# A change to a kernel

A Trainium2 kernel in raw Bass. Each change is traced through the code before it is run; then its result is given, and at the end why.

## The inputs

From the reference program:

~~~python
kernel_name = 'mk_adaln_d1_jaxref_r4_9f0040'
_drawn_inputs = setup_inputs
def setup_inputs(seed: int=0):
    np.random.seed(seed)
    _w = jnp.asarray
    def _L0_attn_setup():
        import jax, jax.numpy as jnp
        import numpy as np
        D_INNER = 256
        STATE = 16
        DT_RANK = 64
        def _combine(carry, nxt):
            a1, b1 = carry
            a2, b2 = nxt
            return (a1 * a2, a2 * b1 + b2)
        key = jax.random.key(seed)
        k_u, k_x, k_dt, k_b = jax.random.split(key, 4)
        u = jax.random.normal(k_u, (2, 512, D_INNER), dtype=jnp.float32)
        A_log = jnp.broadcast_to(jnp.log(jnp.arange(1, STATE + 1, dtype=jnp.float32))[None, :], (D_INNER, STATE))
        W_x = jax.random.normal(k_x, (DT_RANK + 2 * STATE, D_INNER), dtype=jnp.float32) * 0.02
        W_dt = jax.random.normal(k_dt, (D_INNER, DT_RANK), dtype=jnp.float32) * 0.02
        dt_init = jnp.exp(jax.random.uniform(k_b, (D_INNER,), dtype=jnp.float32) * (np.log(0.1) - np.log(0.001)) + np.log(0.001))
        b_dt = dt_init + jnp.log(-jnp.expm1(-dt_init))
        D_param = jnp.ones((D_INNER,), dtype=jnp.float32)
        return {'u': u, 'A_log': A_log, 'W_x': W_x, 'W_dt': W_dt, 'b_dt': b_dt, 'D_param': D_param}
    _L0_attn_in = _L0_attn_setup()
    def _L0_ffn_setup():
        import jax, jax.numpy as jnp
        import numpy as np
        TOP_K = 2
        key = jax.random.key(seed)
        k1, k2, k3 = jax.random.split(key, 3)
        B, S, H, E = (4, 512, 256, 8)
        hidden_states = jax.random.normal(k1, (B, S, H), dtype=jnp.float32)
        Wg = jax.random.normal(k2, (H, E), dtype=jnp.float32) * H ** (-0.5)
        We = jax.random.normal(k3, (E, H, H), dtype=jnp.float32) * H ** (-0.5)
        be = jnp.zeros((E, H), dtype=jnp.float32)
        return {'hidden_states': hidden_states, 'Wg': Wg, 'We': We, 'be': be}
    _L0_ffn_in = _L0_ffn_setup()
    _L0_c = _w((lambda *s: np.random.randn(*s).astype(np.float32) * 0.05)(8, 256))
    _L0_wmod = _w((lambda *s: np.random.randn(*s).astype(np.float32) * 0.05)(256, 6 * 256) * 256 ** (-0.5))
    _d = {'L0_attn_u': _L0_attn_in['u'], 'L0_attn_A_log': _L0_attn_in['A_log'], 'L0_attn_W_x': _L0_attn_in['W_x'], 'L0_attn_W_dt': _L0_attn_in['W_dt'], 'L0_attn_b_dt': _L0_attn_in['b_dt'], 'L0_attn_D_param': _L0_attn_in['D_param'], 'L0_ffn_Wg': _L0_ffn_in['Wg'], 'L0_ffn_We': _L0_ffn_in['We'], 'L0_ffn_be': _L0_ffn_in['be'], 'L0_c': _L0_c, 'L0_wmod': _L0_wmod}
    _x0 = _d['L0_attn_u']
    _d['L0_attn_u'] = jax.random.normal(jax.random.fold_in(jax.random.key(seed), 1), (8, 1024, 256), dtype=_x0.dtype)
    del _x0
    return _d
def setup_inputs(seed=0):
    import zlib
    import numpy as np
    out = dict(_drawn_inputs(seed))
    spreads = {'L0_attn_D_param': (1.0, 0.2), 'L0_ffn_be': (0.0, 0.448)}
    factors = {'L0_attn_A_log': 8.0, 'L0_attn_W_x': 5.976, 'L0_attn_W_dt': 8.0, 'L0_attn_b_dt': 7.774}
    for name, (base, spread) in spreads.items():
        noise = np.random.default_rng([zlib.crc32(name.encode()), seed]).standard_normal(out[name].shape)
        drawn = base * np.exp(spread * noise) if base else spread * noise
        out[name] = jnp.asarray(drawn.astype(out[name].dtype))
    for name, factor in factors.items():
        out[name] = (out[name] * factor).astype(out[name].dtype)
    return out
~~~

## The kernel

This version passes the check below. Lines that stand in the diff are not repeated here, as marked.

~~~python
from contextlib import ExitStack
import concourse.bass as bass
from concourse import mybir
ALU = mybir.AluOpType
ACT = mybir.ActivationFunctionType
AX = mybir.AxisListType
F32 = mybir.dt.float32
F32R = mybir.dt.float32r
NB, L, D, N, R, E = 8, 1024, 256, 16, 64, 8
P, BLK, CH = 128, 8, 512
EPS = 1e-5
SEM_MAX = 1500
class Queue:
    def __init__(self, ctx, nc, name):
        self.ctx, self.nc, self.name = ctx, nc, name
        self.items, self.n, self.k, self.sem = [], SEM_MAX, 0, None
    def do(self, fn, *after):
        if self.n >= SEM_MAX:
            self.sem = self.ctx.enter_context(self.nc.semaphore(f"{self.name}{self.k}"))
            self.k, self.n = self.k + 1, 0
        self.n += 1
        self.items.append((fn, after, self.sem, 1))
        return (self.sem, self.n)
    def dma(self, dst, src, sem, count, *after):
        self.items.append((lambda e: e.dma_start(dst, src), after, sem, 16))
        return (sem, 16 * count)
    def issue(self, eng):
        seen = {}
        for fn, after, sem, by in self.items:
            for s, v in after:
                if seen.get(id(s), 0) < v:
                    eng.wait_ge(s, v)
                    seen[id(s)] = v
            if fn is not None:
                fn(eng).then_inc(sem, by)
def adaln_block(nc, x, A_log, WxT, WdtT, b_dt, D_par, Wg, We, be, cT, wmod, out):
    with ExitStack() as ctx:
        def sb(name, shape, dt=F32):
            return ctx.enter_context(nc.sbuf_tensor(name, shape, dt))
        def sem(name):
# ... lines 41 to 47 stand in the diff
        h2T = sb("h2T", [P, 2, L])
        dt = sb("dt", [P, 2, L])
        dtu = sb("dtu", [P, 2, L])
        rows = sb("rows", [R + E, L])
        dtr, gT = rows[0:R], rows[R:R + E]
        S = sb("S", [P, 2, L], F32R)
        Cr = sb("Cr", [P, N, L])
        av = sb("av", [P, 3, CH])
        h = sb("h", [P, 4, L])
        sp_t = sb("sp_t", [P, 3, CH])
        identf = sb("identf", [P, P])
        selE = sb("selE", [P, 2 * N])
        sel = sb("sel", [P, 2 * N], F32R)
        wx = sb("wx", [P, 2, P])
        wrow = sb("wrow", [R + E, D])
        wdt, beb = wrow[0:R], wrow[R:R + E]
        we = sb("we", [P, 2, E, D])
        wg = sb("wg", [P, 2, E])
        wm = Cr[:, 0:3].rearrange("p n l -> p (n l)").rearrange("p (k m) -> p k m", k=2)
        cc = sb("cc", [P, 4, 2, NB])
        An = sb("An", [P, 3, 2, N])
        bd = sb("bd", [P, 2])
        Dp = sb("Dp", [P, 2])
        md = sb("md", [P, 6, 2, NB])
        mt = sb("mt", [P, 2, 2, NB])
        Dga = sb("Dga", [P, 2, NB])
        gbw = sb("gbw", [NB, 3, D])
        gbr = sb("gbr", [P, D])
        dga = sb("dga", [P, 2, 2, P])
        st = sb("st", [P, 2, BLK, 6])
        mv = sb("mv", [P, 2, BLK, 2])
        rs = sb("rs", [P, 2, 3, BLK])
        mhalf = sb("mhalf", [P, BLK])
        ga_t = sb("ga_t", [P, 7, BLK, E])
        gs = sb("gs", [P, 10, BLK])
        iw = sb("iw", [P, BLK, E])
        acc = sb("acc", [P, 2, D])
        s_x = [sem(f"s_x{i}") for i in range(3)]
        s_o = [sem(f"s_o{i}") for i in range(3)]
        s_w = sem("s_w")
        nw = 0
        def loadw(dst, src):
            nonlocal nw
            nw += 1
            return sp.dma(dst, src, s_w, nw)
        def load_x(b, *after):
            return sp.dma(X[:, b % 3], x[b].rearrange("(k p) d -> p k d", p=P), s_x[b % 3], b // 3 + 1, *after)
        ev_x = {0: load_x(0)}
        loadw(cc[:, 0], cT.rearrange("(k p) b -> p k b", p=P))
        loadw(wm, wmod.rearrange("(k p) m -> p k m", p=P))
        loadw(An[:, 0], A_log.rearrange("(k p) n -> p k n", p=P))
        loadw(bd[:], b_dt)
        loadw(Dp[:], D_par)
        wxv = WxT.rearrange("(k p) e -> p k e", p=P)
        loadw(wx[:, :, 0:96], wxv)
        loadw(wx[:, :, 96:128], wxv[:, :, 64:96])
        loadw(wdt, WdtT)
        loadw(wg[:], Wg.rearrange("(k p) e -> p k e", p=P))
        loadw(beb, be)
        loadw(we[:, 0], We[:, 0:P].rearrange("e p d -> p e d"))
        ev_w = loadw(we[:, 1], We[:, P:2 * P].rearrange("e p d -> p e d"))
        ev_x[1] = load_x(1)
        e = pool.do(lambda g: g.memset(identf[:], 0.0))
        ev_id = pool.do(lambda g: g.affine_select(out=identf[:], in_=identf[:], compare_op=ALU.not_equal, fill=1.0,
                                                  base=0, pattern=[[-1, P]], channel_multiplier=1), e)
        e = pool.do(lambda g: g.memset(selE[:], 0.0))
        for off in (64, 96):
            e = pool.do(lambda g, off=off: g.affine_select(out=selE[:], in_=selE[:], compare_op=ALU.not_equal,
                                                           fill=1.0, base=-off, pattern=[[-1, 2 * N]],
                                                           channel_multiplier=1), e)
        ev_sel = act.do(lambda g: g.activation(sel[:], selE[:], ACT.Copy), e)
        pool.do(lambda g: g.memset(mhalf[:], -0.5))
        for k in range(E):
            ev_c = pool.do(lambda g, k=k: g.memset(iw[:, :, k:k + 1], float(E - k)))
        e = act.do(lambda g: g.activation(An[:, 1], An[:, 0], ACT.Exp), ev_w)
        ev_A = dve.do(lambda g: g.tensor_scalar(An[:, 2], An[:, 1], -1.0, None, ALU.mult), e)
        e = act.do(lambda g: g.activation(cc[:, 1], cc[:, 0], ACT.Exp, scale=-1.0), ev_w)
        e = dve.do(lambda g: g.tensor_scalar(cc[:, 2], cc[:, 1], 1.0, None, ALU.add), e)
        e = dve.do(lambda g: g.reciprocal(cc[:, 3], cc[:, 2]), e)
        e = dve.do(lambda g: g.tensor_tensor(cc[:, 1], cc[:, 0], cc[:, 3], ALU.mult), e)
        for m in range(12):
            for k in range(2):
                ev = pe.do(lambda g, m=m, k=k: g.matmul(ps[:, MB[0], m * NB:(m + 1) * NB], wm[:, k, m * P:(m + 1) * P],
                                                        cc[:, 1, k, :], start=(k == 0), stop=(k == 1)), ev_w, e)
# ... lines 132 to 138 stand in the diff
                                                    op0=ALU.mult, op1=ALU.max), e)
        e = dve.do(lambda g: g.tensor_scalar(mt[:, 1], mt[:, 0], 0.25, None, ALU.max), e)
        e = dve.do(lambda g: g.tensor_scalar(mt[:, 0], md[:, 2], 0.0, 2.0, ALU.is_ge, ALU.mult), e)
        e = dve.do(lambda g: g.scalar_tensor_tensor(out=md[:, 2], in0=mt[:, 0], scalar=-1.0, in1=mt[:, 1],
                                                    op0=ALU.add, op1=ALU.mult), e)
        ev_md = dve.do(lambda g: g.tensor_tensor(Dga[:], md[:, 2], Dp[:].unsqueeze(2).to_broadcast([P, 2, NB]),
                                                 ALU.mult), e)
        for k in range(2):
            ev_wm = e = pe.do(lambda g, k=k: g.matmul(ps[0:NB, MB[1], 0:D], cc[:, 1, k, :], wm[:, k, 5 * D:6 * D],
                                                      start=(k == 0), stop=(k == 1)), ev_cs)
        m_free[1] = e = dve.do(lambda g: g.tensor_copy(gbw[:, 2], ps[0:NB, MB[1], 0:D]), e)
        e = dve.do(lambda g: g.scalar_tensor_tensor(out=gbw[:, 0], in0=gbw[:, 2], scalar=-1.0, in1=gbw[:, 2],
                                                    op0=ALU.mult, op1=ALU.max), e)
        e = dve.do(lambda g: g.tensor_scalar(gbw[:, 1], gbw[:, 0], 0.25, None, ALU.max), e)
        e = dve.do(lambda g: g.tensor_scalar(gbw[:, 0], gbw[:, 2], 0.0, 2.0, ALU.is_ge, ALU.mult), e)
        ev_gb = dve.do(lambda g: g.scalar_tensor_tensor(out=gbw[:, 2], in0=gbw[:, 0], scalar=-1.0, in1=gbw[:, 1],
                                                        op0=ALU.add, op1=ALU.mult), e)
# ... lines 156 to 168 stand in the diff
            nonlocal free_xh
            w = which
            for k in range(BLK):
                dve.do(lambda g, k=k: g.bn_stats(st[:, w, k], src[:, k]), src_ready[k])
                yield
            for k in range(BLK):
# ... lines 175 to 183 stand in the diff
                ex.append(act.do(lambda g, k=k: g.activation(xh[:, k], src[:, k], ACT.Identity,
                                                             bias=rs[:, w, 2, k:k + 1], scale=rs[:, w, 1, k:k + 1]),
# ... lines 186 to 214 stand in the diff
                ev_dga[b][hf] = dve.do(lambda g, hf=hf: g.tensor_scalar(dga[:, w, hf], identf[:], md[:, 2, hf, b:b + 1],
                                                                        None, ALU.mult), ev_id, ev_md,
                                       *([free_dga[b - 2]] if b >= 2 else []))
# ... lines 218 to 230 stand in the diff
                           *([free_S[b - 2]] if b >= 2 else []))
                ev_S[b][c] = m_free[s] = dve.do(
                    lambda g, cs=cs, bank=bank: g.tensor_tensor(S[96:P, w, cs], ps[96:P, bank],
# ... lines 234 to 248 stand in the diff
                er2 = act.do(lambda g, bank=bank, cs=cs: g.activation(dt[:, hf, cs], ps[:, bank], ACT.Relu,
                                                                      bias=bd[:, hf:hf + 1]),
                             *([free_dt[hf]] if hf in free_dt else []))
                m_free[s] = er2
                yield
# ... lines 254 to 260 stand in the diff
                                                            in1=sp_t[:, 1], op0=ALU.mult, op1=ALU.add), e)
                e = dve.do(lambda g, cs=cs: g.tensor_tensor(dt[:, hf, cs], sp_t[:, 1], dt[:, hf, cs], ALU.add), e, er2)
                free_spt = ev_dt[b][hf, c] = e
# ... lines 264 to 300 stand in the diff
            def bc(i):
                return V[i].unsqueeze(2).to_broadcast([P, BLK, E])
            def top1(e, src, j, w1, w2, oh):
                e = dve.do(lambda g: g.tensor_reduce(V[j], T[src], AX.X, ALU.max), e)
                e = dve.do(lambda g: g.tensor_tensor(T[w1], T[src], bc(j), ALU.is_equal), e)
                e = dve.do(lambda g: g.tensor_tensor(T[w2], T[w1], iw[:], ALU.mult), e, ev_c)
                e = dve.do(lambda g: g.tensor_reduce(V[j + 1], T[w2], AX.X, ALU.max), e)
                return dve.do(lambda g: g.tensor_tensor(T[oh], T[w2], bc(j + 1), ALU.is_equal), e)
            e = dve.do(lambda g: g.tensor_reduce(V[0], lg, AX.X, ALU.max), e)
# ... lines 310 to 316 stand in the diff
            e = top1(e, 0, 3, 1, 2, 3)
            yield
            e = dve.do(lambda g: g.scalar_tensor_tensor(out=T[4], in0=T[3], scalar=-2.0, in1=T[0], op0=ALU.mult,
                                                        op1=ALU.add), e)
            e = top1(e, 4, 5, 1, 2, 5)
            yield
            e = dve.do(lambda g: g.tensor_tensor(T[1], T[3], T[5], ALU.add), e)
            e = dve.do(lambda g: g.tensor_tensor(V[7], V[3], V[5], ALU.add), e)
            e = dve.do(lambda g: g.reciprocal(V[8], V[7]), e)
            e = dve.do(lambda g: g.tensor_tensor(T[2], T[1], T[0], ALU.mult), e)
            eg = dve.do(lambda g: g.tensor_tensor(T[6], T[2], bc(8), ALU.mult), e, *([acc_free["g"]] if "g" in acc_free else []))
# ... lines 328 to 482 stand in the diff
        @block.sync
        def _(eng):
            sp.issue(eng)
        @block.gpsimd
        def _(eng):
            pool.issue(eng)
        @block.scalar
        def _(eng):
            eng.preload_act_table_set("natural_log_exp_and_others")
            act.issue(eng)
        @block.vector
        def _(eng):
            dve.issue(eng)
        @block.tensor
        def _(eng):
            pe.issue(eng)
def kernel(**inputs):
    import numpy as _np
    import concourse.bacc as _bacc
    from concourse import mybir as _mybir
    from concourse.bass_utils import run_bass_kernel_spmd as _run
    a = {k: _np.asarray(v) for k, v in inputs.items()}
    ins = {
        "x": a["L0_attn_u"],
        "A_log": a["L0_attn_A_log"],
        "WxT": a["L0_attn_W_x"].T,
        "WdtT": a["L0_attn_W_dt"].T,
        "b_dt": a["L0_attn_b_dt"].reshape(2, 128).T,
        "D_par": a["L0_attn_D_param"].reshape(2, 128).T,
        "Wg": a["L0_ffn_Wg"],
        "We": a["L0_ffn_We"],
        "be": a["L0_ffn_be"],
        "cT": a["L0_c"].T,
        "wmod": a["L0_wmod"],
    }
    nc = _bacc.Bacc("TRN2", target_bir_lowering=False, num_devices=1)
    arrays, args = {}, []
    for name, v in ins.items():
        v = _np.ascontiguousarray(v)
        arrays[f"in_{name}"] = v
        args.append(nc.dram_tensor(f"in_{name}", v.shape, _mybir.dt.from_np(v.dtype), kind="ExternalInput").ap())
    out = nc.dram_tensor("out_0", (NB, L, D), _mybir.dt.float32, kind="ExternalOutput").ap()
    adaln_block(nc, *args, out)
    r = _run(nc, [arrays], core_ids=[0])
    return r.results[0]["out_0"]
~~~

## The check

Each version is built for the chip and then run in the instruction-level simulator with its race detector on. The run must end, and the outputs must be finite and agree with the reference within bounds. A version can fail by a data race, a semaphore race, a deadlock, NaN or inf, wrong values, a read of memory that it has not written, or a refusal by the build. The simulator fills memory that was never written with NaN and refuses most reads of bytes that still belong to an earlier tile. The race detector takes semaphore waits and drains, with what follows from them, as order. Queue order serves between TensorE's matmuls and transposes, except in the row-tile case below; on another engine it does not order a compute instruction's write after an earlier compute instruction's read, whatever the distance. It also counts as data races, when nothing orders them, two engines on one PSUM bank and 32-partition quadrant, reads included; two matmuls from different row tiles of one tiling mode into one bank and quadrant; and two Pool instructions in which different Q7 cores both read or both write the same 16 partitions, the cores being counted from each operand's start partition. A wait on an engine's compute instruction covers its earlier compute instructions. Most reads of SBUF or PSUM bytes last written under another tensor's name are refused, padding included.

## Change 1, to the kernel above

~~~diff
--- before.py
+++ after.py
@@ -41,7 +41,7 @@
             return ctx.enter_context(nc.semaphore(name))
         pe, act, dve, pool, sp = (Queue(ctx, nc, q) for q in ("pe", "act", "dve", "pool", "sp"))
         ps = ctx.enter_context(nc.psum_tensor("ps", [P, 8, CH], F32))
-        BR, Y, FB, MB = (0, 1, 2), (3, 4), 5, (6, 7)
+        BR, Y, MB = (0, 1, 2), (3, 4), (5, 6, 7)
         X = sb("X", [P, 3, BLK, D])
         xh = sb("xh", [P, BLK, D])
         hT = sb("hT", [P, 2, 2, L])
@@ -132,7 +132,7 @@
         ev_cs = e
         mdf = md[:].rearrange("p j h b -> p (j h b)")
         e = dve.do(lambda g: g.tensor_copy(mdf, ps[:, MB[0], 0:96]), ev)
-        m_free = [e, e]
+        m_free = [e, e, e]
         for j in (1, 4):
             e = dve.do(lambda g, j=j: g.tensor_scalar(md[:, j], md[:, j], 1.0, None, ALU.add), e)
         e = dve.do(lambda g: g.scalar_tensor_tensor(out=mt[:, 0], in0=md[:, 2], scalar=-1.0, in1=md[:, 2],
@@ -156,13 +156,22 @@
         m_next = 0
         def take_m():
             nonlocal m_next
-            if m_free[m_next] is None:
-                m_next ^= 1
+            while m_free[m_next] is None:
+                m_next = (m_next + 1) % 3
             s = m_next
-            m_next ^= 1
+            m_next = (m_next + 1) % 3
             fr = m_free[s]
             m_free[s] = None
             return s, MB[s], fr
+        def get_m():
+            while sum(f is not None for f in m_free) < 2:
+                yield 1
+            return take_m()
+        held, now, UB = set(), 0, 2 * N * 2
+        def hold(what):
+            while what in held:
+                yield 1
+            held.add(what)
         ev_hT, ev_S, ev_dt, ev_dtu, ev_dga = {}, {}, {}, {}, {}
         free_S, free_dt, free_xh = {}, {}, None
         def norm(src_ready, which, b, src, dst, dst_free):
@@ -175,9 +184,10 @@
                 e = dve.do(lambda g, k=k: g.bn_aggr(mv[:, w, k], st[:, w, k]), (dve.sem, dve.n))
             e = dve.do(lambda g: g.tensor_scalar(rs[:, w, 0], mv[:, w, :, 1], EPS, None, ALU.add), e)
             e = pool.do(lambda g: g.tensor_tensor(rs[:, w, 1], rs[:, w, 0], mhalf[:], ALU.pow), e, ev_c)
-            yield
+            yield 4
             e = dve.do(lambda g: g.scalar_tensor_tensor(out=rs[:, w, 2], in0=mv[:, w, :, 0], scalar=-1.0,
                                                         in1=rs[:, w, 1], op0=ALU.mult, op1=ALU.mult), e)
+            yield from hold("xh")
             first = free_xh
             ex = []
             for k in range(BLK):
@@ -186,29 +196,34 @@
                                  e, *([first] if first else [])))
                 yield
             evs = {}
+            while which == 0 and b >= 2 and b - 2 not in free_hT:
+                yield 1
+            if which == 0 and b >= 2:
+                dst_free = [free_hT[b - 2]]
             for c in range(2):
                 for hf in range(2):
-                    s, bank, fr = take_m()
+                    s, bank, fr = yield from get_m()
                     for q in range(4):
                         k = 4 * c + q
                         e = pe.do(lambda g, k=k, q=q, hf=hf, bank=bank: g.transpose(
                             ps[:, bank, q * P:(q + 1) * P], xh[:, k, hf * P:(hf + 1) * P], identf[:]), ex[k], fr, ev_id)
                     free_xh = e
+                    yield 1
                     evs[hf, c] = m_free[s] = act.do(
                         lambda g, hf=hf, c=c, bank=bank: g.activation(
                             dst[:, hf, c * CH:(c + 1) * CH], ps[:, bank], ACT.Identity,
                             bias=md[:, 3 * w, hf, b:b + 1], scale=md[:, 3 * w + 1, hf, b:b + 1]),
                         e, ev_md, *dst_free)
                     yield
+            held.discard("xh")
+            yield 1
             return evs
         free_hT, free_dga, free_spt = {}, {}, None
         free_dtr, ev_dtr = {}, {}
         def prologue(b):
             w = b % 2
-            if b >= 1 and b + 1 < NB:
-                ev_x[b + 1] = load_x(b + 1, *([out_done[b - 2]] if b >= 2 else []))
             xs = X[:, b % 3]
-            evs = yield from norm([ev_x[b]] * BLK, 0, b, xs, hT[:, w], [free_hT[b - 2]] if b >= 2 else [])
+            evs = yield from norm([ev_x[b]] * BLK, 0, b, xs, hT[:, w], [])
             ev_hT[b] = evs
             ev_dga[b] = {}
             for hf in range(2):
@@ -218,13 +233,12 @@
             ev_S[b], ev_dtr[b] = {}, {}
             for c in range(2):
                 cs = slice(c * CH, (c + 1) * CH)
-                s, bank, fr = take_m()
+                s, bank, fr = yield from get_m()
                 for k in range(2):
                     e = pe.do(lambda g, k=k, cs=cs, bank=bank: g.matmul(ps[:, bank], wx[:, k], hT[:, w, k, cs],
                                                                         start=(k == 0), stop=(k == 1)),
                               evs[k, c], fr, ev_w)
-                    if k == 0:
-                        yield
+                    yield
                 er = ev_dtr[b][c] = act.do(lambda g, cs=cs, bank=bank: g.activation(dtr[:, cs], ps[0:R, bank], ACT.Copy),
                                            e, *([free_dtr[c]] if c in free_dtr else []))
                 e = act.do(lambda g, cs=cs, bank=bank: g.activation(S[R:P, w, cs], ps[R:P, bank], ACT.Copy), e,
@@ -234,15 +248,19 @@
                                                                 S[96:P, w, cs].bitcast(F32), ALU.subtract), e, er)
                 yield
             ev_dt[b], ev_dtu[b] = {}, {}
+            while now < (b - 1) * UB + UB // 2:
+                yield 1
             yield from delta(b, 0)
         def delta(b, hf):
             nonlocal free_spt
             w = b % 2
+            yield from hold("spt")
             for c in range(2):
                 cs = slice(c * CH, (c + 1) * CH)
-                s, bank, fr = take_m()
+                s, bank, fr = yield from get_m()
                 e = free_dtr[c] = pe.do(lambda g, bank=bank, cs=cs: g.matmul(
                     ps[:, bank], wdt[:, hf * P:(hf + 1) * P], dtr[:, cs], start=True, stop=True), ev_dtr[b][c], fr)
+                yield 1
                 w0 = [free_spt] if free_spt else []
                 e = act.do(lambda g, bank=bank: g.activation(sp_t[:, 0], ps[:, bank], ACT.Abs, bias=bd[:, hf:hf + 1]),
                            e, *w0)
@@ -254,7 +272,7 @@
                 e = act.do(lambda g: g.activation(sp_t[:, 1], sp_t[:, 0], ACT.Exp, scale=-1.0), e)
                 e2 = act.do(lambda g: g.activation(sp_t[:, 2], sp_t[:, 1], ACT.Ln, bias=1.0), e)
                 e = act.do(lambda g: g.activation(sp_t[:, 0], sp_t[:, 1], ACT.Identity, bias=1.0), e2)
-                yield
+                yield 3
                 e = dve.do(lambda g: g.scalar_tensor_tensor(out=sp_t[:, 2], in0=sp_t[:, 0], scalar=-1.0,
                                                             in1=sp_t[:, 2], op0=ALU.add, op1=ALU.subtract), e)
                 e = dve.do(lambda g: g.scalar_tensor_tensor(out=sp_t[:, 1], in0=sp_t[:, 2], scalar=-1.0,
@@ -264,37 +282,39 @@
                 ev_dtu[b][hf, c] = dve.do(lambda g, cs=cs: g.tensor_tensor(
                     dtu[:, hf, cs], dt[:, hf, cs], hT[:, w, hf, cs], ALU.mult), e, ev_hT[b][hf, c])
                 yield
+            held.discard("spt")
         ev_z = {}
         out_done = {}
-        f_free = None
         acc_free = {}
         free_h2T, free_gT = None, None
         def tail(b):
-            nonlocal f_free, free_h2T, free_gT
+            nonlocal free_h2T, free_gT
             xs = X[:, b % 3]
             ex2 = []
             for k in range(0, BLK, 2):
-                s, bank, fr = take_m()
+                s, bank, fr = yield from get_m()
                 for q in range(2):
                     for hf in range(2):
                         e = pe.do(lambda g, k=k, q=q, hf=hf, bank=bank: g.transpose(
                             ps[:, bank, q * D + hf * P:q * D + (hf + 1) * P],
                             hT[:, b % 2, hf, (k + q) * P:(k + q + 1) * P], identf[:]), fr, ev_z[b][hf, k // 4])
-                free_hT[b] = e
-                yield
+                if k == BLK - 2:
+                    free_hT[b] = e
+                yield 1
                 e = m_free[s] = dve.do(lambda g, k=k, bank=bank: g.tensor_tensor(
                     xs[:, k:k + 2].rearrange("p k d -> p (k d)"), ps[:, bank],
                     xs[:, k:k + 2].rearrange("p k d -> p (k d)"), ALU.add), e)
                 ex2 += [e, e]
                 yield
             evs = yield from norm(ex2, 1, b, xs, h2T, [free_h2T] if free_h2T else [])
-            s, bank, fr = take_m()
+            s, bank, fr = yield from get_m()
             for k in range(BLK):
                 for hf in range(2):
                     e = pe.do(lambda g, k=k, hf=hf, bank=bank: g.matmul(
                         ps[:, bank, k * E:(k + 1) * E], h2T[:, hf, k * P:(k + 1) * P], wg[:, hf],
                         start=(hf == 0), stop=(hf == 1)), evs[hf, k // 4], fr)
                 yield
+            yield 1
             lg = ps[:, bank, 0:BLK * E].rearrange("p (k e) -> p k e", e=E)
             T = [ga_t[:, i] for i in range(7)]
             V = [gs[:, i] for i in range(10)]
@@ -310,7 +330,7 @@
             e = dve.do(lambda g: g.tensor_tensor(T[0], lg, bc(0), ALU.subtract), e)
             m_free[s] = e
             e = act.do(lambda g: g.activation(T[1], T[0], ACT.Exp), e)
-            yield
+            yield 2
             e = dve.do(lambda g: g.tensor_reduce(V[1], T[1], AX.X, ALU.add), e)
             e = dve.do(lambda g: g.reciprocal(V[2], V[1]), e)
             e = dve.do(lambda g: g.tensor_tensor(T[0], T[1], bc(2), ALU.mult), e)
@@ -328,155 +348,194 @@
             G = T[6]
             egT = []
             for c in range(2):
-                yield
-                s, bank, fr = take_m()
+                yield 2
+                s, bank, fr = yield from get_m()
                 for q in range(4):
                     k = 4 * c + q
                     e = pe.do(lambda g, k=k, q=q, bank=bank: g.transpose(ps[0:E, bank, q * P:(q + 1) * P], G[:, k],
                                                                          identf[:]), eg, fr)
+                yield 1
                 e = m_free[s] = act.do(lambda g, c=c, bank=bank: g.activation(
                     gT[:, c * CH:(c + 1) * CH], ps[0:E, bank], ACT.Copy), e, *([free_gT] if free_gT else []))
                 egT.append(e)
-            s, bank, fr = take_m()
+            s, bank, fr = yield from get_m()
             e = pe.do(lambda g, bank=bank: g.matmul(ps[:, bank, 0:D], identf[0:NB, b:b + 1].to_broadcast([NB, P]),
                                                     gbw[:, 2], start=True, stop=True), ev_gb, fr)
             egb = m_free[s] = act.do(lambda g, bank=bank: g.activation(gbr[:], ps[:, bank, 0:D], ACT.Copy), e,
                                      *([acc_free["g"]] if "g" in acc_free else []))
+            prev = egb
+            def gate(k, q, s, bank, ready):
+                nonlocal prev
+                a = acc[:, k % 2]
+                if q == 4:
+                    e = m_free[s] = dve.do(lambda g: g.tensor_tensor(a, ps[:, bank, 0:D], a, ALU.add), ready, prev)
+                    e = dve.do(lambda g: g.tensor_tensor(a, a, gbr[:], ALU.mult), e, egb)
+                    e = dve.do(lambda g: g.tensor_tensor(xs[:, k], xs[:, k], a, ALU.add), e)
+                    acc_free["g"] = e
+                    if k % 4 == 3:
+                        k0 = k - 3
+                        out_done[b] = sp.dma(out[b, k0 * P:(k0 + 4) * P].rearrange("(k p) d -> p k d", p=P),
+                                             xs[:, k0:k0 + 4], s_o[b % 3], 2 * (b // 3) + k // 4 + 1, e)
+                    return
+                for r in range(2):
+                    ex = 2 * q + r
+                    if ex == 0:
+                        prev = dve.do(lambda g: g.tensor_scalar(a, ps[:, bank, 0:D], G[:, k, 0:1], None, ALU.mult),
+                                      ready, eg)
+                    else:
+                        prev = dve.do(lambda g, r=r, ex=ex: g.scalar_tensor_tensor(
+                            out=a, in0=ps[:, bank, r * D:(r + 1) * D], scalar=G[:, k, ex:ex + 1], in1=a,
+                            op0=ALU.mult, op1=ALU.add), ready, prev)
+                m_free[s] = prev
+            pending = None
             for k in range(BLK):
-                a = acc[:, k % 2]
-                for q in range(4):
-                    for hf in range(2):
-                        e = pe.do(lambda g, k=k, q=q, hf=hf: g.matmul(
-                            ps[:, FB], h2T[:, hf, k * P:(k + 1) * P],
-                            we[:, hf, 2 * q:2 * q + 2].rearrange("p e d -> p (e d)"), start=(hf == 0),
-                            stop=(hf == 1)), *([f_free] if f_free else []))
-                        yield
-                    free_h2T = e
-                    for r in range(2):
-                        ex = 2 * q + r
-                        if ex == 0:
-                            e = dve.do(lambda g, k=k, a=a: g.tensor_scalar(a, ps[:, FB, 0:D], G[:, k, 0:1], None,
-                                                                           ALU.mult), e, eg)
-                        else:
-                            e = dve.do(lambda g, k=k, a=a, r=r, ex=ex: g.scalar_tensor_tensor(
-                                out=a, in0=ps[:, FB, r * D:(r + 1) * D], scalar=G[:, k, ex:ex + 1], in1=a,
-                                op0=ALU.mult, op1=ALU.add), e, prev)
-                        prev = e
-                    f_free = e
+                for q in range(5):
+                    s, bank, fr = yield from get_m()
+                    if q < 4:
+                        for hf in range(2):
+                            e = pe.do(lambda g, k=k, q=q, hf=hf, bank=bank: g.matmul(
+                                ps[:, bank], h2T[:, hf, k * P:(k + 1) * P],
+                                we[:, hf, 2 * q:2 * q + 2].rearrange("p e d -> p (e d)"), start=(hf == 0),
+                                stop=(hf == 1)), fr)
+                            if hf == 0:
+                                yield
+                        free_h2T = e
+                    else:
+                        e = pe.do(lambda g, k=k, bank=bank: g.matmul(ps[:, bank, 0:D], gT[:, k * P:(k + 1) * P], beb,
+                                                                     start=True, stop=True), egT[k // 4], fr)
+                        free_gT = e
+                    yield
+                    if pending:
+                        gate(*pending)
+                    pending = (k, q, s, bank, e)
+            yield
+            gate(*pending)
+        br_free, a_free, h_free, cr_free, y_free = {}, {}, {}, {}, {}
+        ev_br, ev_cr, ev_a, ev_bm, ev_h = {}, {}, {}, {}, {}
+        def unit(i):
+            b, r = divmod(i, UB)
+            return b, r // (2 * N), r // 2 % N, r % 2
+        def feed(i):
+            b, hf, n, c = unit(i)
+            cs, bk = slice(c * CH, (c + 1) * CH), BR[i % 3]
+            ev_br[i] = pe.do(lambda g: g.matmul(ps[:, bk], sel[R:P, n:n + 1].to_broadcast([R, P]), S[R:P, b % 2, cs],
+                                                start=True, stop=True),
+                             ev_S[b][c], ev_sel, *([br_free[bk]] if bk in br_free else []))
+            free_S[b] = ev_br[i]
+            if hf == 0:
                 s, bank, fr = take_m()
-                e = pe.do(lambda g, k=k, bank=bank: g.matmul(ps[:, bank, 0:D], gT[:, k * P:(k + 1) * P], beb,
-                                                             start=True, stop=True), egT[k // 4], fr)
-                free_gT = e
-                yield
-                e = m_free[s] = dve.do(lambda g, a=a, bank=bank: g.tensor_tensor(a, ps[:, bank, 0:D], a, ALU.add),
-                                       e, prev)
-                e = dve.do(lambda g, a=a: g.tensor_tensor(a, a, gbr[:], ALU.mult), e, egb)
-                e = dve.do(lambda g, a=a, k=k: g.tensor_tensor(xs[:, k], xs[:, k], a, ALU.add), e)
-                acc_free["g"] = e
-                if k % 4 == 3:
-                    k0 = k - 3
-                    out_done[b] = sp.dma(out[b, k0 * P:(k0 + 4) * P].rearrange("(k p) d -> p k d", p=P),
-                                         xs[:, k0:k0 + 4], s_o[b % 3], 2 * (b // 3) + k // 4 + 1, e)
-                yield
-        br_i, a_i, h_i = 0, 0, 0
-        br_free, a_free, h_free, cr_free = {}, {}, {}, {}
-        y_free = {}
-        def ssm(b, bg):
-            nonlocal br_i, a_i, h_i
-            w = b % 2
-            ev_z[b] = {}
-            ecr = {}
-            todo = []
-            def sums(slot, ready, hf, n):
-                for c in range(2):
-                    e = pe.do(lambda g, c=c: g.matmul(ps[:, Y[c]], dga[:, w, hf], h[:, slot, c * CH:(c + 1) * CH],
-                                                      start=(n == 1), stop=(n == N - 1)), ready, ev_dga[b][hf],
-                              *([y_free[c]] if c in y_free else []))
-                h_free[slot] = e
-                if n == N - 1:
-                    for c in range(2):
-                        ev_z[b][hf, c] = y_free[c] = dve.do(lambda g, c=c: g.scalar_tensor_tensor(
-                            out=hT[:, w, hf, c * CH:(c + 1) * CH], in0=hT[:, w, hf, c * CH:(c + 1) * CH],
-                            scalar=Dga[:, hf, b:b + 1], in1=ps[:, Y[c]], op0=ALU.mult, op1=ALU.add), e)
-                    free_dga[b] = e
-            for hf in range(2):
-                for n in range(N):
-                    slot = h_i % 4
-                    h_i += 1
-                    esc = None
-                    for c in range(2):
-                        cs = slice(c * CH, (c + 1) * CH)
-                        bk = BR[br_i % 3]
-                        br_i += 1
-                        ebr = pe.do(lambda g, n=n, cs=cs, bk=bk: g.matmul(ps[:, bk], sel[R:P, n:n + 1].to_broadcast([R, P]), S[R:P, w, cs],
-                                                                          start=True, stop=True),
-                                    ev_S[b][c], ev_sel, *([br_free[bk]] if bk in br_free else []))
-                        if hf == 0:
-                            s, bank, fr = take_m()
-                            e = pe.do(lambda g, n=n, cs=cs, bank=bank: g.matmul(
-                                ps[:, bank], sel[R:P, N + n:N + n + 1].to_broadcast([R, P]), S[R:P, w, cs], start=True, stop=True), fr)
-                            ecr[n, c] = m_free[s] = act.do(lambda g, n=n, cs=cs, bank=bank: g.activation(
-                                Cr[:, n, cs], ps[:, bank], ACT.Copy), e, ev_wm, *([cr_free[n]] if n in cr_free else []))
-                        aslot = a_i % 3
-                        a_i += 1
-                        ea = act.do(lambda g, n=n, hf=hf, cs=cs, aslot=aslot: g.activation(
-                            av[:, aslot], dt[:, hf, cs], ACT.Exp, scale=An[:, 2, hf, n:n + 1]),
-                            ev_dt[b][hf, c], ev_A, *([a_free[aslot]] if aslot in a_free else []))
-                        em = dve.do(lambda g, hf=hf, cs=cs, bk=bk: g.tensor_tensor(
-                            ps[:, bk], ps[:, bk], dtu[:, hf, cs], ALU.mult), ebr, ev_dtu[b][hf, c])
-                        init = 0.0 if c == 0 else h[:, slot, CH - 1:CH]
-                        esc = dve.do(lambda g, slot=slot, cs=cs, bk=bk, aslot=aslot, init=init: g.tensor_tensor_scan(
-                            h[:, slot, cs], av[:, aslot], ps[:, bk], init, ALU.mult, ALU.add), em, ea,
-                            *([h_free[slot]] if slot in h_free else []), *([esc] if esc else []))
-                        br_free[bk] = a_free[aslot] = esc
-                        for _ in range(bg()):
-                            pass
-                    epm = pool.do(lambda g, slot=slot, n=n: g.tensor_tensor(h[:, slot], h[:, slot], Cr[:, n],
-                                                                            ALU.mult), esc, ecr[n, 0], ecr[n, 1])
-                    if hf == 1:
-                        cr_free[n] = epm
-                    for args in todo:
-                        sums(*args)
-                    todo = []
-                    if n % 2:
-                        even = (slot - 1) % 4
-                        e = pool.do(lambda g, slot=slot, even=even: g.tensor_tensor(h[:, even], h[:, even], h[:, slot],
-                                                                                    ALU.add), epm)
-                        h_free[slot] = e
-                        todo = [(even, e, hf, n)]
-                for args in todo:
-                    sums(*args)
-                todo = []
-                free_dt[hf] = ea
-            free_S[b] = ebr
-        def run_all(gens):
-            for g in gens:
-                for _ in g:
-                    pass
+                e = pe.do(lambda g: g.matmul(ps[:, bank], sel[R:P, N + n:N + n + 1].to_broadcast([R, P]),
+                                             S[R:P, b % 2, cs], start=True, stop=True), fr)
+            ev_a[i] = act.do(lambda g: g.activation(av[:, i % 3], dt[:, hf, cs], ACT.Exp,
+                                                    scale=An[:, 2, hf, n:n + 1]),
+                             ev_dt[b][hf, c], ev_A, *([a_free[i % 3]] if i % 3 in a_free else []))
+            free_dt[hf] = ev_a[i]
+            if hf == 0:
+                ev_cr[n, c] = m_free[s] = act.do(lambda g: g.activation(Cr[:, n, cs], ps[:, bank], ACT.Copy), e,
+                                                 ev_wm, *([cr_free[n]] if n in cr_free else []))
+        def times_b(i):
+            b, hf, n, c = unit(i)
+            cs, bk = slice(c * CH, (c + 1) * CH), BR[i % 3]
+            ev_bm[i] = dve.do(lambda g: g.tensor_tensor(ps[:, bk], ps[:, bk], dtu[:, hf, cs], ALU.mult), ev_br[i],
+                              ev_dtu[b][hf, c])
+        def scan(i):
+            b, hf, n, c = unit(i)
+            cs, bk, slot = slice(c * CH, (c + 1) * CH), BR[i % 3], i // 2 % 4
+            init = 0.0 if c == 0 else h[:, slot, CH - 1:CH]
+            e = ev_h[i] = dve.do(lambda g: g.tensor_tensor_scan(h[:, slot, cs], av[:, i % 3], ps[:, bk], init,
+                                                                ALU.mult, ALU.add), ev_bm[i], ev_a[i],
+                                 *([h_free[slot]] if slot in h_free else []), *([ev_h[i - 1]] if c else []))
+            br_free[bk] = a_free[i % 3] = e
+        ev_sum = {}
+        def times_c(i):
+            b, hf, n, c = unit(i)
+            slot, even = i // 2 % 4, (i // 2 - 1) % 4
+            e = pool.do(lambda g: g.tensor_tensor(h[:, slot], h[:, slot], Cr[:, n], ALU.mult), ev_h[i],
+                        ev_cr[n, 0], ev_cr[n, 1])
+            if hf == 1:
+                cr_free[n] = e
+            if n % 2:
+                ev_sum[i] = h_free[slot] = pool.do(lambda g: g.tensor_tensor(h[:, even], h[:, even], h[:, slot],
+                                                                             ALU.add), e)
+        def sums(i):
+            b, hf, n, c = unit(i)
+            w, even = b % 2, (i // 2 - 1) % 4
+            for c in range(2):
+                e = pe.do(lambda g, c=c: g.matmul(ps[:, Y[c]], dga[:, w, hf], h[:, even, c * CH:(c + 1) * CH],
+                                                  start=(n == 1), stop=(n == N - 1)), ev_sum[i], ev_dga[b][hf],
+                          *([y_free[c]] if c in y_free else []))
+            h_free[even] = free_dga[b] = e
+            if n == N - 1:
+                return lambda: gated(b, hf, e)
+        def gated(b, hf, e):
+            for c in range(2):
+                z = hT[:, b % 2, hf, c * CH:(c + 1) * CH]
+                ev_z.setdefault(b, {})[hf, c] = y_free[c] = dve.do(lambda g, c=c, z=z: g.scalar_tensor_tensor(
+                    out=z, in0=z, scalar=Dga[:, hf, b:b + 1], in1=ps[:, Y[c]], op0=ALU.mult, op1=ALU.add), e)
+        work = []
+        def background(i, quota):
+            while quota > 0:
+                ready = [x for x in work if x[1] <= i]
+                if not ready:
+                    return
+                x = ready[0]
+                try:
+                    x[1] = i + (next(x[0]) or 0)
+                except StopIteration:
+                    work.remove(x)
+                quota -= 1
+        def finish(pick=None):
+            k = 1 << 20
+            while work and (pick is None or pick in [x[2] for x in work]):
+                background(k, 1)
+                k += 8
         for _ in prologue(0):
             pass
-        for b in range(NB):
-            work = [delta(b, 1)]
-            if b >= 1:
-                work.append(tail(b - 1))
-            if b + 1 < NB:
-                work.append(prologue(b + 1))
-            counts = [6, 115 if b >= 1 else 0, 34 if b + 1 < NB else 0]
-            total = sum(counts)
-            state = {"u": 0, "done": 0}
-            def steps(work=work, total=total, state=state):
-                state["u"] += 1
-                want = -(-total * state["u"] // 60)
-                while state["done"] < want and work:
-                    try:
-                        next(work[0])
-                    except StopIteration:
-                        work.pop(0)
-                    state["done"] += 1
-                return 0
-            ssm(b, steps)
-            run_all(work)
-        run_all([tail(NB - 1)])
+        for _ in delta(0, 1):
+            pass
+        total = NB * UB
+        late = {}
+        feed(0)
+        feed(1)
+        times_b(0)
+        QUOTA = 3
+        for i in range(total):
+            b, hf, n, c = unit(i)
+            now = i
+            if i % UB == 0:
+                if b >= 1 and b + 1 < NB:
+                    ev_x[b + 1] = load_x(b + 1, *([out_done[b - 2]] if b >= 2 else []))
+                if b >= 1:
+                    work.append([delta(b, 1), i, "delta"])
+                if b + 1 < NB:
+                    work.append([prologue(b + 1), i + 4, "prologue"])
+            if i % UB == 2 and b >= 1:
+                work.append([tail(b - 1), i + 3, "tail"])
+            if i % UB == UB // 2 - 3:
+                finish("delta")
+            if i % UB == UB - 3:
+                finish()
+            if i + 2 < total:
+                feed(i + 2)
+            if i + 1 < total:
+                times_b(i + 1)
+            scan(i)
+            if c == 1:
+                times_c(i)
+                if n % 2:
+                    late.setdefault(i + 4, []).append(lambda i=i: sums(i))
+            for fn in late.pop(i, []):
+                f = fn()
+                if f:
+                    late.setdefault(i + 1, []).append(f)
+            background(i, QUOTA)
+        for k in sorted(late):
+            for fn in late[k]:
+                f = fn()
+                if f:
+                    f()
+        for _ in tail(NB - 1):
+            pass
         for b in range(NB - 3, NB):
             sp.items.append((None, (out_done[b],), None, 0))
         block = ctx.enter_context(nc.Block())
~~~

### Trace

1. Hunks in order.
- Banks: `FB` goes; `MB = (5, 6, 7)`, `m_free` has three entries.
- `take_m` rotates over 3; new `get_m`, `hold`, `held`, `now`, `UB` = 64.
- `norm`: yields carry delays, `hold("xh")`, late lookup of `free_hT`.
- `prologue`: `load_x` moves to the main loop, `get_m`, a wait on `now`.
- `delta`: `hold("spt")`, delays.
- `tail`: `free_hT` set only at the last transpose; the expert matmuls take MB banks; gating is delayed one step through `pending`.
- `ssm` becomes `feed`, `times_b`, `scan`, `times_c`, `sums`, `gated` over i = 0..511, with a `work` list at `QUOTA = 3`.
- No tile changes size.

2. Can the instructions deadlock? Every wait names a count that an earlier `do` or `dma` reaches, so emission order itself satisfies all waits. What remains is a missing key, or a Python loop that never ends.

3. Can `feed` find no bank? `get_m` takes only when `sum(f is not None for f in m_free) < 2` is false, so at least one bank stays free after each take. `feed` takes and returns its bank in one call. `take_m`'s `while` therefore ends.

4. Can `finish` spin? It calls `background(k, 1)`, which always steps the first ready item, and k grows by 8, beyond every delay. If that first item waited on a later one, the loop would never end. In the expert loop `tail` holds two banks at nearly every yield (`pending` plus the new one), so a `prologue` at `get_m` then would starve. The schedule decides; t = i % 64, middle batch:
- t=0: delta(b,1) takes a bank. t=1: two steps, then `yield 3`. t=4: its dve part, then c=1 takes a bank. t=5: two steps. t=8: it ends. The prologue does its eight bn_stats at t=4..7.
- t=9..11: tail transposes k=0,2,4. t=12..14: the prologue fills xh, then waits on `free_hT[b-1]`, holding "xh".
- t=15: tail emits k=6 and sets `free_hT`, which needs no xh. t=16..20: prologue transposes; "xh" is discarded.
- t=21,22: S for both halves. From t=23 it waits for `now`.
- t=28: tail takes "xh". t=32: delta(b+1,0) takes its first bank, at t=36 its second (tail holds one, two free). t=40: the prologue ends.
- tail gating runs t=43..45, gT t=47..51, and the experts begin at t=51.

5. So at t=29 `finish("delta")` has nothing to do, and at t=61 `finish()` holds only tail, which can always gate its own pending bank. For b=0 there is no tail; for b=7 no prologue. The spinning question is answered by the order in step 4.

6. Keys. feed(64) runs at i=62, after `finish()`, so `ev_S[1]` and `ev_dt[1][0,0]` exist. feed(32) runs at i=30, after delta ended. `ev_z[b]` for hf=1: times_c at t=63, `sums` at t=3, `gated` at t=4; tail is ready at `i + 3`, t=5, and `late` runs before `background`. `out_done[b-2]` at the start of b comes from a tail finished at t=61 of b-1.

7. BR and av slots. feed(i+2) uses slot (i+2)%3 = (i-1)%3; `br_free` and `a_free` then hold scan(i-1), emitted one trip before. times_b(i+1) waits `ev_br[i+1]`, and scan(i) waits `ev_bm[i]` and `ev_a[i]`. First trip: feed(0), feed(1), times_b(0), then feed(2) on an unused slot. The three banks rotate without an unordered pair.

8. h slots. n=0 is slot 0 (i=0,1), n=1 slot 1 (i=2,3). times_c(3) frees slot 1 through `h_free[slot]`; sums(3) runs at i=7 and sets `h_free[0]`. scan(8) is the next write of slot 0 and waits on it. The pool add reads the even slot written by an earlier pool multiply; its wait on `e`, a later pool instruction, covers that. c=1 waits `ev_h[i-1]` for the carry.

9. Cr. feed(64) rewrites Cr[:,0] with `cr_free[0]` from times_c(33). times_c(63) looks up `ev_cr[15, ...]`, while by then only n=0 keys have been replaced.

10. dt and dtu. delta(b+1,0) starts at now = 64b+32, when feed has passed unit 31, so `free_dt[0]` is final. dtu[:,0] is rewritten by DVE at t=36 after DVE reads by times_b; does a wait close it? scan(31), at t=31 on DVE, waited `ev_bm[31]`, which covers all those reads. For hf=1, scan(63) does the same before t=4.

11. dtr and sp_t. The prologue writes dtr at t=21,22 with `free_dtr[c]` from delta(b,1), whose matmuls were at t=0 and 4. sp_t has one user at a time through "spt", and Abs waits `free_spt`.

12. xh, hT, dga, S. `first = free_xh` is now read after the hold, so it names the last transpose. hT waits `free_hT[b-2]`, the final tail transpose, which follows `ev_z`; PE finishes in program order, as the Trainium skill states on its TensorE page. `free_dga[b-1]` is final at t=3, before t=21; `free_S` is the last broadcast read.

13. Expert gating. Bank release: `m_free[s] = prev` is the last DVE read of that bank, and the next matmul waits `fr`. PE row tiles differ among users of MB, but each take waits for the evacuation of the previous use. For acc: k=2 rewrites acc[0], whose last read is the xs add of k=0. During k=1, `ready, prev` waits on a later DVE instruction, covering it. Across tails, `eg` waits `acc_free["g"]`. h2T was waited for by the router matmuls over all k. beb uses `egT[k // 4]`.

14. PSUM sharing. The PSUM page of the Trainium skill says two engines may not touch one bank and quadrant together. Bank 5 starts from the mdf copy event and had no earlier use in the setup. In the S step ACT and DVE both read one bank; the DVE instruction waits `e, er` and is itself the release. Y banks: next group's first `sums` waits `y_free[c]`.

15. Deferred lambdas. `feed`, `scan` and the others bind per-call locals that never change; `sums` shadows c but passes `c=c`; `gate` uses its arguments; `lg` is built at once. `prev` is nonlocal and set before `gate`. No stale capture appears.

16. DMA. load_x(b+1) waits `out_done[b-2]`, a count needing both half-stores; slot (b+1)%3 equals (b-2)%3, and `s_x` counts are unchanged. The final sp waits cover the last three batches, which leaves no store unwaited.

17. Weighing. No certain fault was met. The riskiest access is the dtu rewrite beside the pipelined `times_b`, closed by scan's `ev_bm[i]`; the riskiest control is `finish`, closed by the prologue ending near t=40 before the expert loop at t=51. A pass is expected, with the residual risk in a slot hazard among the interleaved generators.

Verdict before the run: it passes the check (chance of passing: 88 in 100).

### Result

The version passed the check.

## Why change 1 passed

A near version failed with a data race:

~~~text
RaceCondition: Single-core race (core 0)
WRITE(dt) without proper synchronization with prior op READ(dt) which is Activation instruction #113, but this WRITE is only synchronized with Activation instructions through #107.
Prior Instruction I-1393 : ACT Activation wait:S[dve0]>=126 out=[dt.float32@av_set+1024:[[1536, 128], [1, 512]]] in=[dt.float32@dt_set:[[2048, 128], [1, 512]], 0, dt.float32@An_set+77:[[96, 128], [1, 1]], 0] func=ActivationFunctionType.Exp  update:S[act0]++1
[cut]
~~~

From that version to this one:

~~~diff
--- before.py
+++ after.py
@@ -168,5 +168,5 @@
                 yield 1
             return take_m()
-        held = set()
+        held, now, UB = set(), 0, 2 * N * 2
         def hold(what):
             while what in held:
@@ -249,4 +249,6 @@
                 yield
             ev_dt[b], ev_dtu[b] = {}, {}
+            while now < (b - 1) * UB + UB // 2:
+                yield 1
             yield from delta(b, 0)
         def delta(b, hf):
@@ -409,5 +411,4 @@
             yield
             gate(*pending)
-        UB = 2 * N * 2
         br_free, a_free, h_free, cr_free, y_free = {}, {}, {}, {}, {}
         ev_br, ev_cr, ev_a, ev_bm, ev_h = {}, {}, {}, {}, {}
@@ -501,4 +502,5 @@
         for i in range(total):
             b, hf, n, c = unit(i)
+            now = i
             if i % UB == 0:
                 if b >= 1 and b + 1 < NB:
~~~

The easiest break was `dt`. `delta(b + 1, 0)` rewrites `dt[:, 0]` while `feed` still reads that half for batch b. `free_dt[hf]` names only reads emitted so far. The later write on VectorE waits only for `e, er2`, so reads emitted after the Relu can stay unordered with it.

The new lines `while now < (b - 1) * UB + UB // 2:` and `now = i` hold `delta(b + 1, 0)` until unit 32 of batch b. `feed(i + 2)` has then emitted every hf=0 unit, the last (31) at trip 29. `free_dt[0]` is final, and ACT waits on it before its Relu.

The near version lacked that gate. The message shows an Exp reading the first 512 columns of `dt`, with scale at `An_set+77`, that is 64 + 13: hf=0, n=13, c=0, unit 26, before unit 32. The write was covered only through Activation #107, while this read is #113. The writer is not named. It is the add into `dt` after `yield 3`: the Relu runs on ACT itself and waits on the last read emitted before it. From #107 to #113 is three hf=0 units, an Exp and a Copy each, so #107 is the Exp of unit 23, which `scan(23)` waited on ahead of the add.

The rule is the check's: a write must be ordered after another engine's earlier read by waits or drains, with what follows from them. The order of emission comes from the code.

On a chip. No chip run of this version is shown, and a pass in the simulator leaves that open.

The trace in hindsight. The forecast was right. Step 10 decided it: "delta(b+1,0) starts at now = 64b+32, when feed has passed unit 31, so `free_dt[0]` is final", which is the near version's fault closed. It did not follow the VectorE add into `dt`, and step 17 ranked the `dtu` rewrite as riskiest instead.

Step 14 is false at "Bank 5 ... had no earlier use in the setup": `MB[0]` is now 5, and the twelve-column-group setup matmuls write it, with `mdf` copied from it. The unused bank is 7. The copy event in `m_free[0]` still orders its reuse.

The schedule in step 4 recounts correctly: bn_stats at t=4..7, prologue end at t=40, experts from t=51. The pass settles its doubt about `finish` spinning.

To carry over. When generators interleave emission with a main loop, check that a captured "last reader" event is final when a rewrite is emitted, including writes emitted after a later yield that wait only on the first write.
